# A change to a kernel

A Trainium2 kernel in raw Bass. Each change is traced through the code before it is run; then its result is given, and at the end why.

## The inputs

The reference program's inputs, by name, type and shape:

~~~text
x: float32 [128, 64, 128]
ctx_1024: float32 [128, 64, 128]
mask_SxS2_ik0: int32 [64, 64]
g_xattn: float32 [2]
g_ffn: float32 [2]
L0_xattn_wq: float32 [128, 128]
L0_xattn_bq: float32 [128]
L0_xattn_wk: float32 [128, 128]
L0_xattn_bk: float32 [128]
L0_xattn_wv: float32 [128, 128]
L0_xattn_bv: float32 [128]
L0_xattn_wo: float32 [128, 128]
L0_xattn_bo: float32 [128]
L0_xattn_time_decay: float32 []
L0_ffn_router_ln_scale: float32 [128]
L0_ffn_router_ln_bias: float32 [128]
L0_ffn_router_w: float32 [8, 128]
L0_ffn_router_b: float32 [8]
L0_ffn_expert_ln_scale: float32 [8, 128]
L0_ffn_expert_ln_bias: float32 [8, 128]
L0_ffn_w1: float32 [8, 512, 128]
L0_ffn_b1: float32 [8, 512]
L0_ffn_w2: float32 [8, 128, 512]
L0_ffn_b2: float32 [8, 128]
L1_xattn_w_q: float32 [128, 1024]
L1_xattn_w_k: float32 [128, 1024]
L1_xattn_w_v: float32 [128, 1024]
L1_xattn_out_w: float32 [128, 1024]
L1_xattn_out_b: float32 [128]
L1_ffn_w1: float32 [512, 128]
L1_ffn_conv_w: float32 [512, 1, 3]
L1_ffn_conv_b: float32 [512]
L1_ffn_w2: float32 [128, 512]
~~~

## The kernel

This version passes the check below. Parts that the changes do not touch are left out, as marked.

~~~python
from contextlib import ExitStack
import numpy as np
import concourse.bass as bass
import concourse.mybir as mybir
F32 = mybir.dt.float32
BF16 = mybir.dt.bfloat16
F16 = mybir.dt.float16
I32 = mybir.dt.int32
U32 = mybir.dt.uint32
ALU = mybir.AluOpType
ACT = mybir.ActivationFunctionType
AX = mybir.AxisListType
P = 128
B, S, D = 128, 64, 128
T = B * S
NT = T // P
H = 16
HP = H // 2
DK0 = D // H
DK1 = 64
E, F = 8, 512
# ... lines 22 to 25 left out
XB = 8
EARLY = 8
# ... lines 28 to 41 left out
def wait(eng, sem, value):
    if isinstance(value, int) and value <= 0:
        return
    eng.wait_ge(sem, value)
# ... lines 46 to 51 left out
def build(nc, a, out):
    keep = ExitStack()
    with keep:
        def kept(name, shape, dt=F32):
            return keep.enter_context(nc.sbuf_tensor(name, shape, dt))
        X = kept("X", [P, NT, D])
# ... lines 58 to 61 left out
        ffn = {"W1": kept("F_W1", [P, F]), "W2": kept("F_W2", [P, FM, D], BF16), "taps": kept("F_taps", [P, FM, 3]),
               "bias": kept("F_bias", [P, FM]), "scale": kept("F_scale", [P, 2]), "W3": kept("F_W3", [P, 3, F]), "W1b": kept("F_W1b", [P, F], BF16)}
        att = {"WQ": kept("L1WQ", [P, H * DK1]), "WK": kept("L1WK", [P, H * DK1]), "WV": kept("L1WV", [P, H * DK1]),
               "WO": kept("L1WO", [P, HP, D]), "bias": kept("L1bias", [P, S]), "bo": kept("L1bo", [P, D])}
        xs = nc.dram_tensor("rows_in", (SLOTS, D), F32, kind="Internal").ap()
        ys = nc.dram_tensor("rows_out", (SLOTS, D), F32, kind="Internal").ap()
        early = {"yr": kept("yr", [P, EARLY, 2, D]), "x1": kept("x1", [P, 2, D]), "stats": kept("stats1", [P, NT, 6]),
                 "mean": kept("mean1", [P, NT]), "rstd": kept("rstd1", [P, NT]), "nv": [kept(f"nv{i}", [P, NT]) for i in range(3)],
                 "yg": kept("yg", [P, 2, GE, D]), "out": [keep.enter_context(nc.semaphore(f"y_out{u}")) for u in range(2)],
                 "cx": kept("cx", [P, 4, P]), "ctx_in": [keep.enter_context(nc.semaphore(f"ctx_in{u}")) for u in range(4)],
                 "in": [keep.enter_context(nc.semaphore(f"early_in{t}")) for t in range(EARLY)]}
        passed = keep.enter_context(nc.semaphore("passed"))
        with ExitStack() as ctx:
            def held(name, shape, dt=F32):
                return ctx.enter_context(nc.sbuf_tensor(name, shape, dt))
            owner = held("owner", [P, NGR], I32)
            row_group = held("row_group", [P, NGR], I32)
            prep = {"mask": held("maski", [P, S], I32), "W2": held("W2f", [P, FM, D])}
            layer0(nc, a, X, ident, gate, weight, slot, owner, row_group, att, ffn, prep, xs, ys)
            expert_groups(nc, a, ident, gate, owner, row_group, xs, ys, passed, att, ffn, prep, X, weight, slot, early)
        attention_ffn(nc, a, X, ident, gate, att, ffn, weight, slot, ys, early, out)
def layer0(nc, a, X, ident, gate, weight, slot, owner, row_group, att, ffn, prep, xs, ys):
    with ExitStack() as ctx:
        def sb(name, shape, dt=F32):
            return ctx.enter_context(nc.sbuf_tensor(f"L0{name}", shape, dt))
        def sem(name):
            return ctx.enter_context(nc.semaphore(f"L0{name}"))
        def ps(name, shape):
            return ctx.enter_context(nc.psum_tensor(f"L0{name}", shape, F32))
        scale = float(np.float32(1.0 / np.sqrt(DK0)))
        SIZES = [8] * 5 + [6, 6, 4, 4, 2, 2]
        NR = len(SIZES)
        LAST = [sum(SIZES[:r + 1]) - 1 for r in range(NR)]
        FIRST = [LAST[r] - SIZES[r] + 1 for r in range(NR)]
        NORMS = [(0, 8), (8, 24), (24, 64)]
        ctxT = sb("ctxT", [P, T])
        wq, wk, wv, wo = sb("wq", [P, D]), sb("wk", [P, D]), sb("wv", [P, D]), sb("wo", [P, D])
        bq, bk = sb("bq", [P, 1]), sb("bk", [P, 1])
        bv, bo = sb("bv", [P, D]), sb("bo", [P, D])
        bvT = sb("bvT", [P, P])
        one_of_4, bkm = sb("one_of_4", [P, 4]), sb("bkm", [P, 4])
        bias, decay = sb("bias", [P, S]), sb("decay", [P, 1])
        rln, rw, rbias, rank = sb("rln", [P, 2]), sb("rw", [P, 2, E]), sb("rbias", [P, E]), sb("rank", [P, E])
        lnb = sb("lnb", [P, P])
        group_no, before = sb("group_no", [P, NGR]), sb("before", [P, P])
        ones, part = sb("ones", [P, P]), sb("part", [P, P])
        zero = sb("zero", [P, G4 * D])
# ... lines 109 to 113 left out
        turned = sb("turned", [P, 2, 3, P])
        QT = sb("QT", [P, 2, P])
        KT = sb("KT", [P, 2, 4, P])
# ... lines 117 to 129 left out
        both = [sb(f"both{r}", [P, E, SIZES[r] + 1]) for r in range(NR)]
        upto = [sb(f"upto{r}", [P, E, SIZES[r] + 1]) for r in range(NR)]
        keep = {n: sb(f"keep{n}", [P, E, n + 1]) for n in set(SIZES)}
# ... lines 133 to 146 left out
        psX = ps("psX", [P, 4, P])
        psQ = ps("psQ", [P, 4, P])
        psO = ps("psO", [P, 512])
        psR = ps("psR", [P, 512])
# ... lines 151 to 158 stand in the diff
        x_in = [sem(f"x_in{c}") for c in range(3)]
        ctx_in = [sem(f"ctx_in{c}") for c in range(3)]
        out = [sem(f"rows_out{w}") for w in range(XR)]
        LX, LQ, LS, LE, LT, LV, LO, LU, LL = 1, 2, 3, 4, 5, 6, 8, 9, 10
        R_RAW, R_RANK, R_SEL = 4, 6, 7
        STEPS = NT + LO + R_SEL + 4
        def step_of(r, phase):
            return LAST[r] + LO + phase
        def chunk(t):
            return next(c for c, (lo, hi) in enumerate(NORMS) if lo <= t < hi)
        def turns_of(k):
            return [(j, k - lag) for j, lag in ((0, LX), (1, LV + 1), (2, LU)) if 0 <= k - lag < NT]
# ... lines 171 to 174 left out
        def route_job(k):
            return LO <= k < NT + LL or any(k == step_of(r, R_RANK) for r in range(NR))
# ... lines 177 to 185 left out
        POOL_FILLS = 8 + 2 * len(keep)
        block = ctx.enter_context(nc.Block(no_gpsimd_drain=True))
        L0_LOADS = [(ident, "ident"), (wk, "wkT0"), (wq, "wqT0"), (wv, "wvT0"), (gate, "gates"), (wo, "woT0"), (bv, "bv0"),
                    (bq, "bq0"), (bk, "bk0"), (one_of_4, "one_of_4"), (decay, "decay"), (bias, "distance"), (bo, "bo0")]
        F_LOADS = [(prep["mask"], "mask"), (att["bo"], "bo1"), (ffn["W1"], "f1T"), (prep["W2"], "f2T"), (ffn["taps"], "taps"),
                   (ffn["bias"], "conv_b")]
        R_LOADS = [(rln, "r_ln"), (rbias, "r_b"), (rank, "rank"), (group_no, "group_no"), (before, "before")]
        @block.sync
        def _(sp):
            xt = a["x"].rearrange("(t p) d -> p t d", p=P)
            def load_x(c):
                lo, hi = NORMS[c]
                sp.dma_start(X[:, lo:hi, :], xt[:, lo:hi, :]).then_inc(x_in[c], 16)
            def load_ctx(c):
                lo, hi = NORMS[c]
                sp.dma_start(ctxT[:, lo * P:hi * P], a["ctxT"][:, lo * P:hi * P]).then_inc(ctx_in[c], 16)
            load_x(0)
            for dst, name in L0_LOADS[7:]:
                sp.dma_start(dst[:], a[name]).then_inc(s["const_in"], 16)
            load_ctx(0)
            sp.wait_ge(x_in[0], 16)
            load_x(1)
            for dst, name in R_LOADS:
                sp.dma_start(dst[:], a[name]).then_inc(s["route_in"], 16)
            sp.dma_start(rw[:, 0, :], a["rwT"]).then_inc(s["route_in"], 16)
# ... lines 211 to 213 left out
            for i, name in enumerate(("wkT1", "wqT1", "wvT1")):
                sp.dma_start(W[i][:], a[name].rearrange("(j p) f -> p j f", p=P)).then_inc(s["w_in"], 16)
            wo1 = a["woT1"].rearrange("(i c p d) e -> c p d i e", i=HP // 2, c=2, p=2)
            for c in range(2):
# ... lines 218 to 224 stand in the diff
                         zero[:].unsqueeze(1).broadcast_to([P, SLOTS // (G4 * P), G4 * D])).then_inc(s["clear_out"], 16)
            for dst, name in F_LOADS:
                sp.dma_start(dst[:], a[name]).then_inc(s["f_in"], 16)
            sp.wait_ge(s["f_in"], 16 * len(F_LOADS))
            sp.wait_ge(s["clear_out"], 16)
        @block.tensor
        def _(pe):
            mm = nc.tensor.matmul
            def turn(k):
                if not turns_of(k):
                    return
                wait(pe, s["turned_out"], sum(bool(turns_of(i)) for i in range(k)))
                for j, t in turns_of(k):
                    if j == 0:
                        wait(pe, s["xn_ready"], t + 1)
                        src = xn[:, t % 2, :]
                    elif j == 1:
                        wait(pe, s["o_ready"], t + 1)
                        src = o[:, t % 2, :]
                    else:
                        wait(pe, s["x_new"], t + 1)
# ... lines 246 to 263 stand in the diff
                    q = slice(64 * b, 64 * b + 64)
                    last = mm(psS[q, 4 * g:4 * g + 4, :], QT[r, t % 2, q], KT[r, t % 2, :, q], start=True, stop=True)
# ... lines 266 to 272 stand in the diff
                pe.wait_ge(s["half_ps"], t + 1)
                score(t, 1)
                score(t, 3).then_inc(s["scores_ps"], 1)
            def turn_probs(t):
                wait(pe, s["exp_ready"], t + 1)
                wait(pe, s["PT_ready"], t)
                for j in range(HP):
                    last = nc.tensor.transpose(psP[:, j, :], sc[:, t % 4, 2 * j:2 * j + 2, :].rearrange("q h k -> q (h k)"),
                                               ident[:])
# ... lines 282 to 287 stand in the diff
                        last = mm(psO[64 * b:64 * b + 64, 18 * j:18 * j + 18], PT[:, t % 2, j, 64 * b:64 * b + 64],
                                  V[:, t % 6, b, j, :], start=True, stop=True)
                last.then_inc(s["pv_ps"], 1)
            def route(k):
                t = k - LO
                wait(pe, s["raw_taken"], raws_until(k))
                wait(pe, s["rank_taken"], 2 * sels_until(k))
                wait(pe, s["x_new"], min(t, NT))
                if 0 <= t < NT:
                    wait(pe, s["turned_out"], t + LV + 1 + 1 - LX)
                    mm(psR[:, out_at:out_at + D], turned[:, (t + LV + 1) % 2, 1, :], wo[:], start=True, stop=False)
                    last = mm(psR[:, out_at:out_at + D], part[:], bo[:], start=False, stop=True)
                t = k - LL
                if 0 <= t < NT:
                    wait(pe, s["turned_out"], t + LU + 1 - LX)
                    r = next(i for i in range(NR) if t <= LAST[i])
                    c = raw_at + 64 * (r % 2) + E * (t - FIRST[r])
                    last = mm(psR[:, c:c + E], turned[:, (t + LU) % 2, 2, :], rw[:, 1, :], start=True, stop=True)
                for r in range(NR):
                    if k == step_of(r, R_RANK):
                        n = SIZES[r]
                        pe.wait_ge(s["both_ready"], r + 1)
                        if r == NR - 1:
                            mm(psR[:, count_at:count_at + E], ones[:], upto[r][:, :, n], start=True, stop=True)
                        dst = psR[:, rank_at:rank_at + E * n]
                        mm(dst, before[:], both[r][:, :, 1:n + 1], start=True, stop=False)
                        last = mm(dst, ones[:], upto[r][:, :, 0:n], start=False, stop=True)
                if route_job(k):
                    last.then_inc(s["route_ps"], 1)
            def turn_weight(n):
                if n == 0:
                    pe.wait_ge(s["w_in"], 16 * 7)
# ... lines 320 to 323 left out
                last.then_inc(s["prod_ps"], 1)
            def set_out_bias():
                nc.tensor.transpose(psR[:, set_at:set_at + P], bv[:], ident[:]).then_inc(s["set_ps"], 1)
# ... lines 327 to 357 stand in the diff
            for j in range(2):
                dst = psR[:, 128 * j:128 * j + NPAIR]
                for h in range(2):
                    last = mm(dst, values4[:, 2 * j + h, :], onehot[:, h, :], start=(h == 0), stop=(h == 1))
            last.then_inc(s["spread_ps"], 1)
        @block.scalar
        def _(act):
            def take_turned(k):
                made = turns_of(k)
                if not made:
# ... lines 368 to 390 stand in the diff
            def take_probs(t):
                wait(act, s["PT_ps"], t + 1)
                wait(act, s["pv_ps"], t - 1)
# ... lines 394 to 398 left out
                                     ACT.Copy).then_inc(s["prod_out"], 1)
            for dst, name in L0_LOADS[:7]:
                act.dma_start(dst[:], a[name]).then_inc(s["const_in"], 16)
# ... lines 402 to 416 stand in the diff
            nc.scalar.activation(m2[:], m2[:], ACT.Exp).then_inc(s["weighed"], 1)
        @block.vector
        def _(dve):
# ... lines 420 to 424 left out
            def stat(t):
                dve.wait_ge(x_in[chunk(t)], 16)
                vec.bn_stats(stats[:, t, :], X[:, t, :]).then_inc(s["stats_one"], 1)
            def norm1(c, i):
                lo, hi = NORMS[c]
                at = slice(lo, hi)
                st = stats[:, at, :]
                mu, y, v, d, b = mean[:, at], rstd[:, at], nv[0][:, at], nv[1][:, at], nv[2][:, at]
                if i == 0:
                    dve.wait_ge(s["stats_one"], hi)
                else:
                    dve.wait_ge(s["norm1_step"], norm1_done[c])
# ... lines 437 to 460 left out
                ins.then_inc(s["norm1_step"], 1)
            def layernorm(t):
                wait(dve, s["norm1_step"], norm1_done[chunk(t)])
                wait(dve, s["turn_ps"], t - 1)
                vec.tensor_scalar(xn[:, t % 2, :], X[:, t, :], mean[:, t:t + 1], rstd[:, t:t + 1], ALU.subtract,
                                  ALU.mult).then_inc(s["xn_ready"], 1)
            def add_bias(t):
                wait(dve, s["scores_ps"], t + 1)
                wait(dve, s["PT_ps"], t - 3)
                vec.tensor_tensor(sc[:, t % 4, :, :], psS[:], bias[:].unsqueeze(1).broadcast_to([P, H, S]),
                                  ALU.add).then_inc(s["scores_out"], 1)
            def tops(t):
                dve.wait_ge(s["scores_out"], t + 1)
                wait(dve, s["shifted"], t - 1)
                vec.tensor_reduce(top[:, t % 2, :], sc[:, t % 4, :, :], AX.X, ALU.max).then_inc(s["top_ready"], 1)
            def invert(t):
                dve.wait_ge(s["pv_ps"], t + 1)
                vec.reciprocal(rden[:, t % 2, :].rearrange("q (j p) -> q j p", p=2),
                               psO[:, 0:18 * HP].rearrange("q (j c) -> q j c", c=18)[:, :, 16:18]).then_inc(s["inverted"], 1)
            def divide(t):
                dve.wait_ge(s["inverted"], t + 1)
                if t >= 2:
                    dve.wait_ge(s["turn_ps"], t - 2 + LV + 1)
# ... lines 484 to 487 left out
            def add_x(t):
                dve.wait_ge(s["route_ps"], route_jobs(t + LO))
# ... lines 490 to 493 left out
            def route(r, i):
                n = SIZES[r]
                at = slice(FIRST[r], LAST[r] + 1)
# ... lines 497 to 563 left out
                elif i == 30:
                    ins = vec.scalar_tensor_tensor(ot, ot, 1.0, wide(m3[:, at], n), ALU.mult, ALU.is_equal)
                elif i == 31:
                    ins = vec.scalar_tensor_tensor(chosen, fi, 1.0, ot, ALU.mult, ALU.add)
                elif i == 32:
                    if r:
                        dve.wait_ge(s["carried"], r)
                    vec.tensor_tensor_scan(upto[r][:].rearrange("q e i -> q (e i)"), keep[n][:].rearrange("q e i -> q (e i)"),
# ... lines 572 to 584 left out
                elif i == 38:
                    vec.tensor_reduce(slotf[:, at, 0], fi, AX.X, ALU.add).then_inc(s["slots_found"], 1)
                    return
                elif i == 39:
                    vec.tensor_reduce(slotf[:, at, 1], ot, AX.X, ALU.add).then_inc(s["slots_found"], 1)
                    return
                elif i == 40:
                    dve.wait_ge(s["slots_found"], 2 * r + 2)
                    vec.tensor_scalar(slot[:, at, :], slotf[:, at, :], 0.0, None, ALU.add).then_inc(s["slots_ready"], 1)
# ... lines 594 to 599 left out
            def routes(k, j):
                for r in range(NR):
                    phase = k - step_of(r, 0)
                    if 1 <= phase <= R_SEL:
                        route(r, 6 * (phase - 1) + j)
# ... lines 605 to 610 left out
                dve.wait_ge(s["slots_ready"], r + 1)
                wait(dve, out[t % XR], 32 * (t // XR))
                vec.tensor_scalar(xr[:, t % XR, :], X[:, t, :], mean2[:, t:t + 1], rstd2[:, t:t + 1], ALU.subtract,
                                  ALU.mult).then_inc(s["xr_ready"], 1)
# ... lines 615 to 626 stand in the diff
                                         ALU.add).then_inc(s["set_out"], 1)
            def set_router():
                dve.wait_ge(s["route_in"], 16 * (len(R_LOADS) + 1))
                vec.tensor_scalar(base[:], group_no[:, 0:E], float(XROWS), None, ALU.mult).then_inc(s["made"], 1)
                vec.tensor_scalar(both[0][:, :, 0], group_no[:, 0:E], float(XROWS // P), None, ALU.mult).then_inc(s["made"], 1)
# ... lines 632 to 638 stand in the diff
                steps3[0] += 1
                ins.then_inc(s["table_step"], 1)
                dve.wait_ge(s["table_step"], steps3[0])
            EG = XROWS // (GE * P)
# ... lines 643 to 664 left out
            early = list(range(NORMS[1][0], NORMS[2][1]))
            for k in range(STEPS):
# ... lines 667 to 676 left out
                if 0 <= k - LV < NT:
                    invert(k - LV)
                    divide(k - LV)
                if 0 <= k - LO < NT:
                    add_x(k - LO)
                    new_stats(k - LO)
                for t in early[4 * k:4 * k + 4]:
                    stat(t)
                if k == 2:
                    set_out_bias()
                if k == 4:
                    set_router()
                if k == LO:
# ... lines 690 to 735 left out
        def _(pool):
# ... lines 737 to 746 left out
            def fill(dst, value):
                fills[0] += 1
                nc.gpsimd.memset(dst, value).then_inc(s["filled"], 1)
                pool.wait_ge(s["filled"], fills[0])
# ... lines 751 to 755 left out
            fill(Vs[64:128, :, 16:17], 0.0)
            fill(Vs[64:128, :, 17:18], 1.0)
            fill(part[:], 1.0 / P)
            fill(ones[:], 1.0)
# ... lines 760 to 766 stand in the diff
                if k == min(i for i in range(STEPS) if sent[i]):
                    pool.wait_ge(s["zero_out"], 16)
                for t in sent[k]:
# ... lines 770 to 772 left out
def expert_groups(nc, a, ident, gate, owner, row_group, xs, ys, passed, att, ffn, prep, X, weight, slot, early):
    with ExitStack() as ctx:
        def sb(name, shape, dt=F32):
            return ctx.enter_context(nc.sbuf_tensor(f"G{name}", shape, dt))
        def sem(name):
            return ctx.enter_context(nc.semaphore(f"G{name}"))
# ... lines 779 to 783 left out
        yg = early["yg"]
        psX = ctx.enter_context(nc.psum_tensor("GpsX", [P, W], F32))
        psH = ctx.enter_context(nc.psum_tensor("GpsH", [P, 2, FM, W], F32))
        psY = ctx.enter_context(nc.psum_tensor("GpsY", [P, 2, 512 // D, D], F32))
        s = {n: sem(n) for n in ["x_ps", "xT_ready", "h_ps", "h_ready", "y_ps", "y_ready"]}
        w_in = [sem(f"w_in{w}") for w in range(XB)]
        x_in = [sem(f"x_in{w}") for w in range(XB)]
        y_out = early["out"]
# ... lines 792 to 794 left out
        bias, bo, WO, maski, W2 = att["bias"], att["bo"], att["WO"], prep["mask"], prep["W2"]
        W1, W2q, taps, wmean, W3 = ffn["W1"], ffn["W2"], ffn["taps"], ffn["scale"], ffn["W3"]
        diag = sb("diag", [P, 3, FM, P])
        ones, wsum, wrec = sb("ones", [P, P]), sb("wsum", [P, 2]), sb("wrec", [P, 2])
        psw = ctx.enter_context(nc.psum_tensor("Gpsw", [P, 512], F32))
        prep_step, sum_ps = sem("prep_step"), sem("sum_ps")
        TAPS_SPREAD = 26
        early_in = early["in"]
        yr, x1, stats1, mean1, rstd1, nv = early["yr"], early["x1"], early["stats"], early["mean"], early["rstd"], early["nv"]
# ... lines 804 to 808 left out
        block = ctx.enter_context(nc.Block(no_gpsimd_drain=True))
        @block.sync
        def _(sp):
            def load(t, u, w):
                wait(sp, s["y_ready"], t - XB + 1)
                c, n = COLUMN[t], blocks(t)
                e = sp.value_load(owner[0:1, c:c + 1], min_val=0, max_val=E - 1)
                sp.dma_start(wx[:, w:w + 1, :], a["experts"][bass.ds(e, 1), :, :].rearrange("e p f -> p e f")).then_inc(w_in[w], 16)
                g = sp.value_load(row_group[0:1, c:c + 1], min_val=0, max_val=(XGROUPS if n == GE else XBLOCKS) - 1)
# ... lines 818 to 821 left out
            for t in range(4):
                sp.dma_start(early["cx"][:, t, :], a["ctxT"][:, t * P:(t + 1) * P]).then_inc(early["ctx_in"][t], 16)
        @block.tensor
        def _(pe):
            mm = nc.tensor.matmul
# ... lines 827 to 832 left out
            def hidden(t, u, w):
                wait(pe, s["xT_ready"], t + 1)
                wait(pe, w_in[w], 2 * (t - w) + 16)
# ... lines 836 to 848 left out
            def weight_sums(t, u, w):
                if isinstance(t, int) and t == 1:
                    pe.wait_ge(prep_step, 3)
                    mm(psw[:, 0:2], ones[:], wsum[:], start=True, stop=True).then_inc(sum_ps, 1)
# ... lines 853 to 860 left out
        def _(act):
            def gelu(t, u, w):
                wait(act, s["y_ps"], t - 1)
                for m in range(FM):
                    if m % 2 == 0:
                        wait(act, s["h_ps"], 2 * t + m // 2 + 1)
                    nc.scalar.activation(hT[:, u, m, 0:blocks(t) * P], psH[:, u, m, 0:blocks(t) * P], ACT.Gelu,
                                         bias=wx[:, w, ob1 + m:ob1 + m + 1]).then_inc(s["h_ready"], 1)
            stepped(NGR, [(0, gelu)])
        @block.vector
        def _(dve):
            def take_x(t, u, w):
                wait(dve, s["x_ps"], t + 1)
                wait(dve, w_in[w], 2 * (t - w) + 16)
# ... lines 875 to 890 left out
            def prepare(t, u, w):
                if not isinstance(t, int):
                    return
                scale = float(np.float32(1.0 / np.sqrt(DK1)))
# ... lines 895 to 934 left out
            def early_norm(t, u, w):
                if not (isinstance(t, int) and t == EARLY_AT + EARLY):
                    return
                at = slice(0, EARLY)
# ... lines 939 to 974 left out
def attention_ffn(nc, a, X, ident, gate, att, ffn, weight, slot, ys, early, out):
    with ExitStack() as ctx:
        def sb(name, shape, dt=F32):
            return ctx.enter_context(nc.sbuf_tensor(f"L1{name}", shape, dt))
        def sem(name):
            return ctx.enter_context(nc.semaphore(f"L1{name}"))
        def ps(name, shape):
            return ctx.enter_context(nc.psum_tensor(f"L1{name}", shape, F32))
        scale = float(np.float32(1.0 / np.sqrt(DK1)))
        WQ, WK, WV, WO, bias, bo = att["WQ"], att["WK"], att["WV"], att["WO"], att["bias"], att["bo"]
        W1, W2q, taps, cb, wmean, W3 = ffn["W1b"], ffn["W2"], ffn["taps"], ffn["bias"], ffn["scale"], ffn["W3"]
        W = G4 * P
        CR, YR, SR = 4, EARLY, 3
        cx = early["cx"]
        yr, x1, stats1, mean1, rstd1 = early["yr"], early["x1"], early["stats"], early["mean"], early["rstd"]
        xn = sb("xn", [P, 2, D])
        xnT = sb("xnT", [P, 2, P])
        KT, QT = sb("KT", [P, 2, HP, P]), sb("QT", [P, 2, HP, P])
# ... lines 993 to 999 left out
        nv = early["nv"] + [sb(f"nv{i}", [P, NT]) for i in range(3, 6)]
# ... lines 1001 to 1018 left out
        psF = ps("psF", [P, 512])
        s = {n: sem(n) for n in [
            "consts", "x_one", "x_mid", "x_mid_stats", "norm1_step", "xn_ready", "xnT_ps", "xnT_ready", "k_ps", "k_ready", "q_ps", "q_ready",
            "v_ps", "v_ready", "scores_ps", "scores_out", "top_ready", "shifted", "exp_ready", "den_ready", "rden_ready",
            "probs_ready", "PT_ps", "PT_ready", "pv_ps", "OT_ready", "out_ps", "bo_added", "x_new", "x_stats",
            "norm2_step", "xq_ready", "x_ps", "xqT_ready", "steps_ps", "steps_ready", "h_ps", "h_scaled", "c_act", "c_1", "conv", "th_ready", "hs_ready",
            "t_ps", "am_done", "step_ready", "scl_ready", "inv_ready", "z_out", "b_ps", "q_out", "o_ps", "x_fin", "stored"]}
        ctx_in = early["ctx_in"]
        rows_in = early["in"]
        NORMS = [(0, EARLY)] + [(i, i + 8) for i in range(EARLY, NT, 8)]
        collects = {}
        for t in range(EARLY, NT):
            collects.setdefault(max(1 + (t - EARLY) // 2, t - 13), []).append(t)
        fetches = {k - 1: ts for k, ts in collects.items()}
        LN, LX, LV, LT, LO = 0, 1, 2, 3, 4
        FN, FX, FH, FT, FB = 7, 10, 11, 16, 17
        LAST = NT + LT
# ... lines 1036 to 1058 left out
            v = (flat(ps) if len(ps.shape) == 3 else ps).bitcast(dt)
            return v[:, 0:W]
        def tile(k, lag):
            return k - lag if 0 <= k - lag < NT else None
        block = ctx.enter_context(nc.Block(no_gpsimd_drain=True))
        def store(sp, t):
            sp.wait_ge(s["x_fin"], t + 1)
            sp.dma_start(out[t * P:(t + 1) * P, :], X[:, t, :]).then_inc(s["stored"], 16)
        @block.sync
        def _(sp):
            for t in range(NT):
                wait(sp, s["v_ps"], 2 * (t - CR) + 2)
                wait(sp, s["k_ps"], 2 * (t - CR) + 2)
                if t >= CR:
                    sp.dma_start(cx[:, t % CR, :], a["ctxT"][:, t * P:(t + 1) * P]).then_inc(ctx_in[t % CR], 16)
                if t >= FB + 4:
                    store(sp, t - FB - 4)
            for t in range(NT - FB - 4, NT):
                store(sp, t)
            sp.wait_ge(s["stored"], 16 * NT)
        @block.tensor
        def _(pe):
            mm = nc.tensor.matmul
            freed = {"M": None, "F": None, "T0": (s["OT_ready"], 2 * NT), "T1": (s["OT_ready"], 2 * NT),
                     "Y0": (s["v_ready"], 2 * NT), "Y1": (s["v_ready"], 2 * NT), "S0": (s["scores_out"], NT), "S1": (s["scores_out"], NT)}
            def take_bank(bank, sem, value):
                if freed[bank]:
                    pe.wait_ge(*freed[bank])
                freed[bank] = (sem, value)
            def turn_x(t):
                pe.wait_ge(s["xn_ready"], t + 1)
                take_bank("M", s["xnT_ready"], t + 1)
                nc.tensor.transpose(psM[:, 0, :], xn[:, t % 2, :], ident[:]).then_inc(s["xnT_ps"], 1)
            def project_k(t, c):
                if c == 0:
                    pe.wait_ge(ctx_in[t % CR], 16 * (t // CR) + 16)
                wait(pe, s["v_ready"], 2 * (t - 2) + c + 1)
                for i in range(4):
                    j = 4 * c + i
                    last = mm(psY[:, c, i * P:(i + 1) * P], WK[:, j * P:(j + 1) * P], cx[:, t % CR, :], start=True, stop=True)
                last.then_inc(s["k_ps"], 1)
            def project_q(t, c):
                pe.wait_ge(s["xnT_ready"], t + 1)
                pe.wait_ge(s["k_ready"], 2 * t + c + 1)
                for i in range(4):
                    j = 4 * c + i
                    last = mm(psY[:, c, i * P:(i + 1) * P], WQ[:, j * P:(j + 1) * P], xnT[:, t % 2, :], start=True, stop=True)
                last.then_inc(s["q_ps"], 1)
            def project_v(t, b):
                pe.wait_ge(s["q_ready"], min(2 * (t + 1) + b + 1, 2 * NT))
                for p in range(2):
                    rhs = WV[:].rearrange("f (j p d) -> f p j d", p=2, d=DK1)[:, p, :, :]
                    last = mm(psY[64 * p:64 * p + 64, b, :], cx[:, t % CR, 64 * b:64 * b + 64], rhs, start=True, stop=True)
                last.then_inc(s["v_ps"], 1)
            def scores(t):
                pe.wait_ge(s["q_ready"], 2 * t + 2)
                wait(pe, s["scores_out"], t)
                for j in range(HP):
                    for p in range(2):
                        r = slice(64 * p, 64 * p + 64)
                        for b in range(2):
                            q = slice(64 * b, 64 * b + 64)
                            last = mm(psS[q, p, j, :], QT[r, t % 2, j, q], KT[r, t % 2, j, q], start=True, stop=True)
                last.then_inc(s["scores_ps"], 1)
# ... lines 1123 to 1131 left out
            def values(t):
                pe.wait_ge(s["v_ready"], 2 * t + 2)
                pe.wait_ge(s["PT_ready"], 2 * t + 2)
                for i in range(HP // 2):
                    for b in range(2):
                        q = slice(64 * b, 64 * b + 64)
                        for e in range(2):
                            for p in range(2):
                                r = slice(64 * p, 64 * p + 64)
                                last = mm(psT[64 * e:64 * e + 64, p, i, q], V[r, t % 2, b, 2 * i + e, :],
                                          PT[r, t % 2, 2 * i + e, q], start=True, stop=True)
                last.then_inc(s["pv_ps"], 1)
# ... lines 1144 to 1166 left out
            def hidden(n):
# ... lines 1168 to 1171 left out
                mm(ps, W1[:, m * P:(m + 1) * P], xiT[:, g % 2, :], start=True, stop=True).then_inc(s["h_ps"], 1)
            def hidden_and_conv(n):
# ... lines 1174 to 1181 left out
                mm(h[:, :, 0:S - 1], W3[:, 2, of], x[:, :, 1:S], start=False, stop=True).then_inc(s["h_ps"], 1)
            def turn_h(t):
# ... lines 1184 to 1189 left out
                last.then_inc(s["t_ps"], 1)
            def turn_back(t):
                pe.wait_ge(s["z_out"], t + 1)
# ... lines 1193 to 1198 left out
                last.then_inc(s["b_ps"], 1)
            def project(t):
                pe.wait_ge(s["q_out"], t + 1)
# ... lines 1202 to 1205 left out
                last.then_inc(s["o_ps"], 1)
# ... lines 1207 to 1257 left out
        def _(act):
# ... lines 1259 to 1262 left out
            def take_k(t, c):
                act.wait_ge(s["k_ps"], 2 * t + c + 1)
                wait(act, s["scores_ps"], t - 1)
# ... lines 1266 to 1271 left out
            def take_v(t, b):
                act.wait_ge(s["v_ps"], 2 * t + b + 1)
                wait(act, s["pv_ps"], t - 1)
                nc.scalar.activation(V[:, t % 2, b, :, :], psY[:, b, :].rearrange("k (j d) -> k j d", j=HP),
                                     ACT.Copy).then_inc(s["v_ready"], 1)
            def exps(t):
                act.wait_ge(s["shifted"], t + 1)
                nc.scalar.activation(sc[:, t % SR, :, :], sc[:, t % SR, :, :], ACT.Exp, scale=scale).then_inc(s["exp_ready"], 1)
            def take_probs(t, c):
                act.wait_ge(s["PT_ps"], 2 * t + c + 1)
                wait(act, s["pv_ps"], t - 1)
                nc.scalar.activation(PT[:, t % 2, 4 * c:4 * c + 4, :], psT[:, c, :, :], ACT.Copy).then_inc(s["PT_ready"], 1)
            def take_o(t, c):
                act.wait_ge(s["pv_ps"], t + 1)
# ... lines 1286 to 1299 left out
            def centre(n):
# ... lines 1301 to 1303 left out
                nc.scalar.activation(hc[:, m, :], bank("hidden", n)[1], ACT.Identity, bias=cb[:, m:m + 1],
                                     scale=taps[:, m, 1:2]).then_inc(s["c_act"], 1)
            def tanh(n):
                g, m = n // FM, n % FM
                act.wait_ge(s["conv"], n + 1)
                wait(act, s["t_ps"], G4 * (g - 1))
                nc.scalar.activation(hs[:, g % 2, m, :], hc[:, m, :], ACT.Tanh, scale=0.5).then_inc(s["th_ready"], 1)
            def silu(n):
                g, m = n // FM, n % FM
                act.wait_ge(s["h_ps"], n + 1)
                wait(act, s["t_ps"], G4 * (g - 1))
                nc.scalar.activation(hs[:, g % 2, m, :], bank("hidden", n)[1], ACT.Silu, bias=cb[:, m:m + 1]).then_inc(s["hs_ready"], 1)
            def rounding(t):
                act.wait_ge(s["scl_ready"], t + 1)
                wait(act, s["b_ps"], t - 1)
                nc.scalar.activation(z[:, t % 2, :, :].rearrange("q m f -> q (m f)"), bank("turn", t)[1], ACT.Identity, bias=nround[:, 0:1],
                                     scale=scl2[:, t:t + 1]).then_inc(s["z_out"], 1)
            def take_z(t):
                act.wait_ge(s["b_ps"], t + 1)
                wait(act, s["o_ps"], t - 1)
                nc.scalar.activation(qT[:, t % 2, :, :].rearrange("f m q -> f (m q)"), halves(bank("back", t)[1], F16), ACT.Identity,
                                     bias=nround[:, 1:2]).then_inc(s["q_out"], 1)
# ... lines 1326 to 1375 left out
        def _(dve):
# ... lines 1377 to 1412 left out
            def norm1(c, i):
                at = slice(*NORMS[c])
                if i == 0:
                    dve.wait_ge(s["x_mid_stats"], NORMS[c][1] - EARLY)
                else:
                    dve.wait_ge(s["norm1_step"], done1[c])
                steps1[0] += 1
                done1[c] = steps1[0]
                moments(i, stats1[:, at, :], mean1[:, at], rstd1[:, at], nv[0][:, at], nv[1][:, at],
                        nv[2][:, at]).then_inc(s["norm1_step"], 1)
            def ffn_in(g, i):
                at = slice(G4 * g, G4 * g + G4)
# ... lines 1425 to 1474 left out
            def layernorm(t):
                wait(dve, s["norm1_step"], done1[chunk(t)])
                wait(dve, s["xnT_ps"], t - 1)
                vec.tensor_scalar(xn[:, t % 2, :], X[:, t, :], mean1[:, t:t + 1], rstd1[:, t:t + 1], ALU.subtract,
                                  ALU.mult).then_inc(s["xn_ready"], 1)
            def add_bias(t):
                dve.wait_ge(s["scores_ps"], t + 1)
                wait(dve, s["PT_ps"], 2 * (t - SR) + 2)
                vec.tensor_tensor(sc[:, t % SR, :, :].rearrange("q (j p) k -> q p j k", p=2), psS[:],
                                  bias[:].unsqueeze(1).unsqueeze(1).broadcast_to([P, 2, HP, S]),
                                  ALU.add).then_inc(s["scores_out"], 1)
            def tops(t):
                dve.wait_ge(s["scores_out"], t + 1)
# ... lines 1488 to 1503 left out
            def scale(n):
# ... lines 1505 to 1528 left out
            def largest(t):
                dve.wait_ge(s["t_ps"], t + 1)
                vec.tensor_reduce(am2[:, t:t + 1], bank("turn", t)[1], AX.X, ALU.max, apply_absolute_value=True).then_inc(s["am_done"], 1)
            def scales(t):
                c = slice(t, t + 1)
                doubled = 2.0 if t < FIRST_DIRECT else 1.0
                dve.wait_ge(s["am_done"], t + 1)
                vec.tensor_scalar(step2[:, c], am2[:, c], doubled * 1e-5, 1.0 / 127.0, ALU.max, ALU.mult).then_inc(s["step_ready"], 1)
                dve.wait_ge(s["step_ready"], t + 1)
                vec.reciprocal(scl2[:, c], step2[:, c]).then_inc(s["scl_ready"], 1)
                vec.tensor_scalar(inv2[:, c], step2[:, c], wmean[:, 1:2], 1.0 / doubled, ALU.mult, ALU.mult).then_inc(s["inv_ready"], 1)
            def residual(t):
                dve.wait_ge(s["inv_ready"], t + 1)
                dve.wait_ge(s["o_ps"], t + 1)
                vec.scalar_tensor_tensor(X[:, t, :], bank("project", t)[1][:, 0:D], inv2[:, t:t + 1], X[:, t, :], ALU.mult,
                                         ALU.add).then_inc(s["x_fin"], 1)
# ... lines 1545 to 1599 left out
        def _(pool):
# ... lines 1601 to 1610 left out
            def add_bo(t):
                pool.wait_ge(s["xn_ready"], t + 1)
# ... lines 1613 to 1619 left out
            for u in range(2):
                pool.wait_ge(early["out"][u], 16 * ((NGR + 1 - u) // 2))
# ... lines 1622 to 1680 left out
~~~

## The check

Each version is built for the chip and then run in the instruction-level simulator with its race detector on. The run must end, and the outputs must be finite and agree with the reference within bounds. A version can fail by a data race, a semaphore race, a deadlock, NaN or inf, wrong values, a read of memory that it has not written, or a refusal by the build. The simulator fills memory that was never written with NaN and refuses most reads of bytes that still belong to an earlier tile.

## Change 1, to the kernel above

~~~diff
--- before.py
+++ after.py
@@ -151,8 +151,8 @@
         raw_at, rank_at, count_at, out_at = 0, 128, 192, 256
         set_at = out_at
         s = {n: sem(n) for n in [
-            "const_in", "route_in", "w_in", "f_in", "gates_done", "masked", "filled", "zeroed", "zero_out", "clear_out", "set_ps", "set_out", "made",
-            "norm1_step", "stats_one", "xn_ready", "turn_ps", "turned_out", "qkv_ps", "qkv_ready", "half_ps", "scores_ps", "scores_out",
+            "const_in", "route_in", "w_in", "f_in", "gates_done", "filled", "zero_out", "clear_out", "set_ps", "set_out", "made",
+            "norm1_step", "stats_one", "xn_ready", "turn_ps", "turned_out", "kq_ps", "kq_ready", "v_ps", "v_ready", "half_ps", "scores_ps", "scores_out",
             "top_ready", "shifted", "exp_ready", "PT_ps", "PT_ready", "pv_ps", "inverted", "o_ready", "x_new", "x_stats",
             "route_ps", "raw_taken", "rank_taken", "route_step", "both_ready", "slots_found", "slots_ready", "xr_ready",
             "carried", "table_step", "spread", "spread_ps", "apart", "weighed", "prod_ps", "prod_out"]}
@@ -218,7 +218,7 @@
                 for p in range(2):
                     sp.dma_start(att["WO"][64 * c:64 * c + 64, 4 * p:4 * p + 4, :],
                                  wo1[c, p, :, :, :]).then_inc(s["w_in"], 16)
-            sp.wait_ge(s["zeroed"], 1)
+            sp.wait_ge(s["filled"], POOL_FILLS + 1)
             sp.dma_start(xs.rearrange("(g p i) d -> p g (i d)", p=P, i=G4),
                          zero[:].unsqueeze(1).broadcast_to([P, SLOTS // (G4 * P), G4 * D])).then_inc(s["zero_out"], 16)
             sp.dma_start(ys.rearrange("(g p i) d -> p g (i d)", p=P, i=G4),
@@ -246,18 +246,20 @@
                         src = X[:, t, :]
                     last = nc.tensor.transpose(psX[:, j, :], src, ident[:])
                 last.then_inc(s["turn_ps"], 1)
-            def project_qkv(t):
+            def project_kq(t):
                 wait(pe, ctx_in[chunk(t)], 16)
-                wait(pe, s["qkv_ready"], t)
+                wait(pe, s["v_ready"], t)
                 wait(pe, s["turned_out"], t + 1)
-                at = slice(t * P, t * P + P)
-                mm(psQ[:, 1, :], wk[:], ctxT[:, at], start=True, stop=True)
+                mm(psQ[:, 1, :], wk[:], ctxT[:, t * P:t * P + P], start=True, stop=True)
+                mm(psQ[:, 0, :], wq[:], turned[:, (t + LX) % 2, 0, :], start=True, stop=True).then_inc(s["kq_ps"], 1)
+            def project_v(t):
+                wait(pe, s["kq_ready"], t + 1)
                 for b in range(2):
                     for p in range(2):
                         rhs = wv[:].rearrange("i (j p d) -> i p j d", p=2, d=DK0)[:, p, :, :]
-                        mm(psQ[64 * p:64 * p + 64, 2, 64 * b:64 * b + 64], ctxT[:, t * P + 64 * b:t * P + 64 * b + 64], rhs,
-                           start=True, stop=True)
-                mm(psQ[:, 0, :], wq[:], turned[:, (t + LX) % 2, 0, :], start=True, stop=True).then_inc(s["qkv_ps"], 1)
+                        last = mm(psQ[64 * p:64 * p + 64, 2, 64 * b:64 * b + 64], ctxT[:, t * P + 64 * b:t * P + 64 * b + 64],
+                                  rhs, start=True, stop=True)
+                last.then_inc(s["v_ps"], 1)
             def score(t, g):
                 r = slice(32 * g, 32 * g + 32)
                 for b in range(2):
@@ -266,7 +268,7 @@
                 return last
             def scores_even(t):
                 wait(pe, s["scores_out"], t)
-                wait(pe, s["qkv_ready"], t + 1)
+                wait(pe, s["kq_ready"], t + 1)
                 score(t, 0)
                 score(t, 2).then_inc(s["half_ps"], 1)
             def scores_odd(t):
@@ -282,6 +284,7 @@
                 last.then_inc(s["PT_ps"], 1)
             def values(t):
                 wait(pe, s["PT_ready"], t + 1)
+                wait(pe, s["v_ready"], t + 1)
                 wait(pe, s["o_ready"], t)
                 for j in range(HP):
                     for b in range(2):
@@ -327,31 +330,32 @@
                 pe.wait_ge(s["set_out"], 1)
                 mm(psR[:, set_at:set_at + P], bvT[:], wo[:], start=True, stop=True).then_inc(s["set_ps"], 1)
             def set_router():
-                pe.wait_ge(s["made"], 6)
+                pe.wait_ge(s["made"], 7)
                 mm(psR[:, 0:E], part[:], rw[:, 1, :], start=True, stop=True)
                 mm(psR[:, E:2 * E], lnb[:], rw[:, 0, :], start=True, stop=True).then_inc(s["set_ps"], 1)
             pe.wait_ge(s["const_in"], 16 * len(L0_LOADS))
             pe.wait_ge(s["filled"], POOL_FILLS)
             for k in range(STEPS):
                 if 0 <= k - LQ < NT:
-                    project_qkv(k - LQ)
+                    project_kq(k - LQ)
                 turn(k)
                 if 0 <= k - LT < NT:
                     turn_probs(k - LT)
+                if k == LO:
+                    pe.wait_ge(s["set_out"], 2)
+                    pe.wait_ge(s["made"], 9)
+                route(k)
+                if 0 <= k - LQ < NT:
+                    scores_even(k - LQ)
+                    project_v(k - LQ)
                 if 0 <= k - LV < NT:
                     values(k - LV)
                 if 0 <= k - LQ < NT:
-                    scores_even(k - LQ)
+                    scores_odd(k - LQ)
                 if k == 2:
                     set_out_bias()
                 if k == 4:
                     set_router()
-                if k == LO:
-                    pe.wait_ge(s["set_out"], 2)
-                    pe.wait_ge(s["made"], 8)
-                route(k)
-                if 0 <= k - LQ < NT:
-                    scores_odd(k - LQ)
                 if 0 <= k - NT - LV - 1 < 6:
                     turn_weight(k - NT - LV - 1)
             pe.wait_ge(s["spread"], 2)
@@ -368,23 +372,26 @@
                     return
                 lo, hi = made[0][0], made[-1][0] + 1
                 wait(act, s["turn_ps"], sum(bool(turns_of(i)) for i in range(k + 1)))
-                wait(act, s["qkv_ps"], min(k - 2 - LX + 1, NT))
+                wait(act, s["kq_ps"], min(k - 2 - LX + 1, NT))
                 if k - 2 >= LV + 1:
                     wait(act, s["route_ps"], route_jobs(k - 2 + LL - LU if k - 2 >= LU else k - 2 + LO - LV - 1))
                 nc.scalar.activation(turned[:, k % 2, lo:hi, :], psX[:, lo:hi, :], ACT.Copy).then_inc(s["turned_out"], 1)
-            def take_qkv(t):
-                wait(act, s["qkv_ps"], t + 1)
+            def take_kq(t):
+                wait(act, s["kq_ps"], t + 1)
                 wait(act, s["scores_ps"], t - 1)
-                wait(act, s["pv_ps"], t - 5)
                 nc.scalar.activation(QT[:, t % 2, :], psQ[:, 0, :], ACT.Identity, bias=bq[:, 0:1])
                 for i in range(4):
-                    nc.scalar.activation(KT[:, t % 2, i, :], psQ[:, 1, :], ACT.Identity, bias=bkm[:, i:i + 1],
-                                         scale=one_of_4[:, i:i + 1])
+                    last = nc.scalar.activation(KT[:, t % 2, i, :], psQ[:, 1, :], ACT.Identity, bias=bkm[:, i:i + 1],
+                                                scale=one_of_4[:, i:i + 1])
+                last.then_inc(s["kq_ready"], 1)
+            def take_v(t):
+                wait(act, s["v_ps"], t + 1)
+                wait(act, s["pv_ps"], t - 5)
                 for p in range(2):
                     r = slice(64 * p, 64 * p + 64)
                     last = nc.scalar.activation(V[r, t % 6, :, :, DK0 * p:DK0 * p + DK0],
                                                 psQ[r, 2, :].rearrange("k (b j d) -> k b j d", b=2, d=DK0), ACT.Copy)
-                last.then_inc(s["qkv_ready"], 1)
+                last.then_inc(s["v_ready"], 1)
             def exps(t):
                 wait(act, s["shifted"], t + 1)
                 nc.scalar.activation(sc[:, t % 4, :, :], sc[:, t % 4, :, :], ACT.Exp, scale=scale).then_inc(s["exp_ready"], 1)
@@ -402,15 +409,17 @@
             act.wait_ge(s["const_in"], 16 * len(L0_LOADS))
             nc.scalar.activation(gate[:], gate[:], ACT.Tanh).then_inc(s["gates_done"], 1)
             act.wait_ge(s["filled"], POOL_FILLS)
-            act.wait_ge(s["masked"], 1)
+            act.wait_ge(s["made"], 2)
             for k in range(STEPS):
                 if 0 <= k - LQ < NT:
-                    take_qkv(k - LQ)
+                    take_kq(k - LQ)
                 take_turned(k)
                 if 0 <= k - LT < NT:
                     take_probs(k - LT)
                 if 0 <= k - LE < NT:
                     exps(k - LE)
+                if 0 <= k - LQ < NT:
+                    take_v(k - LQ)
                 if 0 <= k - NT - LV - 1 < 6:
                     take_weight(k - NT - LV - 1)
             act.wait_ge(s["apart"], 1)
@@ -615,12 +624,12 @@
             def set_masks():
                 dve.wait_ge(s["const_in"], 16 * len(L0_LOADS))
                 vec.tensor_scalar(bias[:], bias[:], decay[:, 0:1], -1.0 / scale, ALU.mult, ALU.mult).then_inc(s["made"], 1)
-                vec.tensor_scalar(bkm[:], one_of_4[:], bk[:, 0:1], None, ALU.mult).then_inc(s["masked"], 1)
+                vec.tensor_scalar(bkm[:], one_of_4[:], bk[:, 0:1], None, ALU.mult).then_inc(s["made"], 1)
                 dve.wait_ge(s["gates_done"], 1)
                 vec.tensor_scalar(wo[:], wo[:], gate[:, 0:1], None, ALU.mult).then_inc(s["made"], 1)
             def set_out_bias():
                 dve.wait_ge(s["set_ps"], 1)
-                dve.wait_ge(s["made"], 2)
+                dve.wait_ge(s["made"], 3)
                 vec.tensor_copy(bvT[:], psR[:, set_at:set_at + P]).then_inc(s["set_out"], 1)
                 dve.wait_ge(s["set_ps"], 2)
                 vec.scalar_tensor_tensor(bo[:], bo[:], gate[:, 0:1], psR[:, set_at:set_at + D], ALU.mult,
@@ -632,7 +641,7 @@
                 vec.tensor_copy(lnb[:], rln[:, 1:2].broadcast_to([P, P])).then_inc(s["made"], 1)
                 vec.tensor_scalar(rw[:, 1, :], rw[:, 0, :], rln[:, 0:1], None, ALU.mult).then_inc(s["made"], 1)
                 dve.wait_ge(s["set_ps"], 3)
-                dve.wait_ge(s["made"], 6)
+                dve.wait_ge(s["made"], 7)
                 vec.scalar_tensor_tensor(rw[:, 1, :], psR[:, 0:E], -1.0, rw[:, 1, :], ALU.mult, ALU.add).then_inc(s["made"], 1)
                 vec.tensor_tensor(rbias[:], psR[:, E:2 * E], rbias[:], ALU.add).then_inc(s["made"], 1)
             def link(ins):
@@ -760,7 +769,7 @@
             for n in keep:
                 fill(keep[n][:, :, 0:1], 0.0)
                 fill(keep[n][:, :, 1:n + 1], 1.0)
-            nc.gpsimd.memset(zero[:], 0.0).then_inc(s["zeroed"], 1)
+            nc.gpsimd.memset(zero[:], 0.0).then_inc(s["filled"], 1)
             for k in range(STEPS):
                 if 0 <= k - LS < NT:
                     shift(k - LS)
~~~

### Trace

1. The hunks in order.
 - Semaphore list: `masked`, `zeroed`, `qkv_ps`, `qkv_ready` go; `kq_ps`, `kq_ready`, `v_ps`, `v_ready` come.
 - SP: the wait before the zero stores becomes `filled >= POOL_FILLS + 1`.
 - PE: `project_qkv` splits into `project_kq` (psQ columns 1 and 0) and `project_v` (psQ column 2).
 - PE: `scores_even` waits on `kq_ready`; `values` gains a `v_ready` wait.
 - PE: `set_router` waits for `made` 7, the LO gate for 9; `route` moves ahead of the scores, `values` after `scores_even` and `project_v`, and `scores_odd` ahead of the two set-up calls.
 - ACT: `take_turned` uses `kq_ps`; `take_qkv` splits; `take_v` runs after `exps`; the start waits for `made` 2.
 - DVE: the bkm write increments `made`; waits go 2→3 and 6→7.
 - Pool: the zero memset increments `filled`.

2. `made`. All printed increments are on DVE: bias 1, bkm 2, wo 3, base 4, both[0] 5, lnb 6, rw 7, then rw 8 and rbias 9. ACT's `wait_ge(made, 2)` needs bkm. DVE's wait for 3 before the bvT copy covers wo, and PE reads wo only after `set_out` 1. PE's 7 covers lnb and rw; 9 covers the final rw and rbias. Could ACT's wait of 2 close a cycle through wo's `gates_done`? ACT increments `gates_done` before that wait, and bkm precedes the wo wait. Unprinted DVE waits on `made`, if any, are not visible. However, the raw scores that rbias joins come through `route_ps`, issued by PE after `made` 9, so that path orders rbias. The bias table reaches `add_bias` through ACT's `made` 2, `kq_ready` and `scores_ps`. The renumbering is consistent.

3. `filled`. `fill` increments and then waits for its own count, so at most one fill is outstanding. The zero memset follows them all. Its increment is number POOL_FILLS + 1 if the fills number POOL_FILLS = 8 + 2·4 = 16. Printed: two Vs fills, part, ones and eight keep fills, making twelve; four more would have to stand in lines 751 to 755, which are left out. PE and ACT already wait for this exact constant. All increments come from one engine in a fixed order, so no different increment meets the SP wait.

4. psQ. It is [P,4,128] fp32, 2048 bytes, one bank. By the Trainium skill's PSUM page, a TensorE write beside an ACT read in one bank and quadrant collides whatever the columns, so K/Q and V need complete handshakes. For t=0: PE writes columns 1 and 0, `kq_ps`=1. ACT reads them five times, `kq_ready`=1 on the last KT copy. PE's `project_v` does `wait(pe, s["kq_ready"], t + 1)` before touching column 2. `v_ps`=1, ACT reads, `v_ready`=1. PE's `project_kq(1)` does `wait(pe, s["v_ready"], t)` = 1. At t=63 the same holds with 64, 64, 64 and an entry wait of 63. No read overlaps a write of the bank. Every matmul has start and stop, so cleared bits lose no sum.

5. Can `kq_ready` rise before QT is written? Only the last of five ACT instructions increments; the Trainium skill calls ScalarE's queue strict FIFO, so the earlier four precede it. Likewise `v_ready` sits on the second V copy.

6. Buffer reuse. QT and KT use slot t%2: `take_kq(t)` waits for `scores_ps` t-1, so scores(t-2) is complete. V uses slot t%6: `take_v(t)` waits for `pv_ps` t-5, so values(t-6) is complete; at t=6 that is 1, values(0). `values(t)` now waits for `v_ready` t+1, which replaces the order formerly inherited through `qkv_ready`. `turned` slot k%2 last held x tile k-3, read by project_kq(k-3); `take_turned` waits for `kq_ps` k-2, exactly that projection. The increment is on the wq matmul, the one that reads `turned`.

7. First trips for deadlock. At k=2: PE kq(0), turn(2), no route job, scores_even(0) on `kq_ready` 1. ACT: take_kq(0), take_turned(2), take_v(0). PE's project_v(0) feeds take_v(0); scores_odd(0) follows, then set_out_bias. PE's set_out_bias, which DVE's set_out_bias waits for, now follows scores_odd(0): scores_odd(0) no longer stands behind the `set_out` 1 wait, and the `half_ps` wait now ahead of set_out_bias is met by PE's own scores_even(0).

8. Middle trip k=40. PE kq(38) needs `v_ready` 38: take_v(37) at ACT step 39, after exps(35). That adds a dependency on shift(35), Pool step 38, whose scores were made at PE step 37. PE's turn_probs(35) in step 40 needs exps(35) anyway, and the printed DVE waits on turns (`layernorm`, `divide`) ask for earlier turns. take_probs(34), also ahead of take_v(37), needs PT from PE step 39. No cycle. take_v(38) needs project_v(38), which follows route(40) on PE.

9. Does moving `values` after `route` close a cycle? Route at a rank step waits for `both_ready`, whose producer on DVE (near i=32, phase 6) may fall in that same step. DVE's invert(k-6) waits for `pv_ps` from values(k-6), now issued after route(k). If the producer followed invert, the engines would lock. The printed DVE loop goes directly from `invert`/`divide` to `add_x(k - LO)`, which waits for `route_ps` through step k's job, since it consumes that job's output. In the passing version, anything route(k) needs from DVE must therefore precede add_x(k-8). There is no routes call between invert and add_x, so it also precedes invert. For k=8..69, every step with both values and a route job, add_x is present. At k≥70 there is no values. The same argument serves `raw_taken` and `rank_taken`, whose count helpers are left out. No deadlock from this move.

10. Does route(k), running earlier, lose an order over psR? It previously followed values(k-6), whose `o_ready` k-6 proves divide(k-7) finished. Route itself waits for `x_new` k-8, meaning add_x(k-9), which stands after divide(k-7) in DVE step k-1, so that order remains. It also previously followed scores_even's `scores_out` wait; psR readers have their own counts, `raw_taken`, `rank_taken` and `x_new`. At k=8 there is no x_new wait, but `set_out` 2 and `made` 9 cover every printed set-up read of psR.

11. PE neighbours. scores_even writes psS banks 0 and 1 with row tiles 0 and 2; scores_odd brings row tiles 1 and 3 into those banks and keeps `pe.wait_ge(s["half_ps"], t + 1)`. The inserted project_v and values write psQ and psO, different tensors. psO reuse keeps `o_ready` t.

12. Tail. k=65 carries kq(63), v(63); values(63) at k=69 waits for `v_ready` 64, so psQ is read out before turn_weight starts at k=71. take_turned's count caps at NT = 64, which `kq_ps` reaches. Removed names occur in no remaining printed line; left-out lines cannot be checked.

13. Weighing: no printed handshake is missing. The riskiest access is project_v writing the bank ACT has just read for K and Q, closed by `wait(pe, s["kq_ready"], t + 1)`. The riskiest order is route before values, closed by add_x following invert directly. The remaining doubt lies in unprinted fill counts and route-count helpers. The forecast is a pass.

Verdict before the run: it passes the check (chance of passing: 88 in 100).

### Result

The version passed the check.

## Why change 1 passed

A near version failed with a data race:

~~~text
PsumBankConflict: PSUM bank conflict (core 0): PE WRITE(L0psQ) and the earlier Activation READ(L0psQ) both use PSUM bank 5, partitions 0-31, and nothing orders them: the earlier instruction is Activation instruction #14 and engine PE is only synchronized with Activation instructions through #9.
Prior Instruction I-4358 : ACT Activation out=[dt.float32@L0KT_set+384:[[1024, 128], [1, 128]]] in=[dt.float32@L0psQ_set+128:[[512, 128], [1, 128]], dt.float32@L0bkm_set+3:[[4, 128], [1, 1]], dt.float32@L0one_of_4_set+3:[[4, 128], [1, 1]], 0] func=ActivationFunctionType.Identity  update:S[L0kq_ready]++1
[cut]
~~~

From that version to this one (the hunks that bear on the fault; 11 others are left out):

~~~diff
--- before.py
+++ after.py
@@ -250,10 +249,10 @@
             def project_kq(t):
                 wait(pe, ctx_in[chunk(t)], 16)
-                wait(pe, s["kq_ready"], t)
+                wait(pe, s["v_ready"], t)
                 wait(pe, s["turned_out"], t + 1)
                 mm(psQ[:, 1, :], wk[:], ctxT[:, t * P:t * P + P], start=True, stop=True)
                 mm(psQ[:, 0, :], wq[:], turned[:, (t + LX) % 2, 0, :], start=True, stop=True).then_inc(s["kq_ps"], 1)
             def project_v(t):
-                wait(pe, s["v_ready"], t)
+                wait(pe, s["kq_ready"], t + 1)
                 for b in range(2):
                     for p in range(2):
@@ -345,12 +344,12 @@
                 if k == LO:
                     pe.wait_ge(s["set_out"], 2)
-                    pe.wait_ge(s["made"], 8)
+                    pe.wait_ge(s["made"], 9)
                 route(k)
                 if 0 <= k - LQ < NT:
+                    scores_even(k - LQ)
                     project_v(k - LQ)
                 if 0 <= k - LV < NT:
                     values(k - LV)
                 if 0 <= k - LQ < NT:
-                    scores_even(k - LQ)
                     scores_odd(k - LQ)
                 if k == 2:
~~~

The riskiest place is `psQ`. K, Q and V occupy different columns of one 2048-byte bank. The Trainium skill's PSUM page states the deciding rule: a TensorE write and a ScalarE read collide in the same bank and quadrant even at disjoint columns.

Two full handshakes keep the engines apart. `project_v` does `wait(pe, s["kq_ready"], t + 1)`, raised by the last KT copy. `project_kq` does `wait(pe, s["v_ready"], t)`, raised by the last V copy.

In the near version, `project_kq` waited for `kq_ready` t and `project_v` for `v_ready` t, and `scores_even`, whose wait is `kq_ready` t+1, came after `project_v`. The message names Activation #14, the copy into `L0KT_set+384` that updates `kq_ready`, against a PE write to `L0psQ`. PE was synchronised only through #9. The pair is likely `project_v(0)` against the fourth KT copy of `take_kq(0)`, since `project_kq(1)` already waited for that copy.

The near version's other gap, `project_kq(t)` against `take_v(t-1)`, would likely conflict too; its message does not show it. Moving `scores_even` ahead also puts its `kq_ready` t+1 wait before `project_v`. That order without the new wait: not run.

The trace in hindsight. Step 4 decided it: both handshakes on the `psQ` bank, with values 1 at t=0 and 64 at t=63. Step 3 took four of the 16 fills from left-out lines. Steps 9 and 10 leaned on route-count helpers that are left out; step 9 inferred the DVE order from the passing version and the printed order of `invert`, `divide` and `add_x`. Step 12 could not see where `turn_weight` writes. The pass settles those doubts for the simulator: the `made` and `filled` counts are met and moving `route` before `values` closes no cycle. It settles nothing about the chip.

To carry over. When one projection is split into two jobs that still share a PSUM bank, check that each job's first write waits for the other job's last read of that bank, because the conflict is by bank and quadrant and not by column.
